# Embedding lookups, pairwise dot products and a three-layer MLP over 2048 rows

A Trainium2 kernel in raw Bass, and a series of changes to it. Each change is traced through the code, then its result is given.

The kernel runs 16 tiles of 128 batch rows, in four blocks of four tiles. GpSimd gathers rows of the 19 large tables into two `rows` buffers, while the seven small tables are looked up by one-hot matmuls into PSUM. The vector and tensor engines turn the gathered features into two `feats` buffers, the tensor engine's share by way of PSUM and the scalar engine; the tensor engine forms group products, the scalar engine reads out their diagonal blocks, and the vector engine packs 351 pair products per row. The tensor engine transposes the pairs into `mlp_a` and runs three layers through `mlp_b` and `mlp_a`, with ReLU on the scalar engine, and the sync engine stores each result. Every cross-engine order is a counted semaphore, and tile t+1's features and products are prepared during tile t's layers.

## The inputs

The reference program's inputs, by name, type and shape:

~~~text
r_dense_features: float32 [2048, 128]
ids: int32 [2048, 26]
tbl_0: float32 [12500, 128]
tbl_1: float32 [1250, 128]
tbl_2: float32 [1250, 128]
tbl_3: float32 [12500, 128]
tbl_4: float32 [125000, 128]
tbl_5: float32 [1250, 128]
tbl_6: float32 [1250, 128]
tbl_7: float32 [12500, 128]
tbl_8: float32 [12500, 128]
tbl_9: float32 [12500, 128]
tbl_10: float32 [1000, 128]
tbl_11: float32 [12500, 128]
tbl_12: float32 [12500, 128]
tbl_13: float32 [1000, 128]
tbl_14: float32 [1250, 128]
tbl_15: float32 [12500, 128]
tbl_16: float32 [1250, 128]
tbl_17: float32 [1000, 128]
tbl_18: float32 [1250, 128]
tbl_19: float32 [1000, 128]
tbl_20: float32 [1250, 128]
tbl_21: float32 [1000, 128]
tbl_22: float32 [1250, 128]
tbl_23: float32 [1000, 128]
tbl_24: float32 [1000, 128]
tbl_25: float32 [1250, 128]
W_top1: float32 [607, 512]
b_top1: float32 [512]
W_top2: float32 [512, 256]
b_top2: float32 [256]
W_top3: float32 [256, 1]
~~~

## The kernel

This version passes the check below.

~~~python
import numpy as np
import concourse.bass as bass
from concourse import mybir
from contextlib import ExitStack
F32 = mybir.dt.float32
F32R = mybir.dt.float32r
I32 = mybir.dt.int32
ALU = mybir.AluOpType
ACT = mybir.ActivationFunctionType
P = 128
D = 128
BATCH = 2048
TILES = BATCH // P
JT = 4
BLOCKS = TILES // JT
BS = JT * P
N_TABLES = 26
SMALL = (10, 13, 17, 19, 21, 23, 24)
LARGE = tuple(f for f in range(N_TABLES) if f not in SMALL)
SMALL_ROWS = 1000
CH = 8
CP = SMALL_ROWS // CH
NS, NG = len(SMALL), len(LARGE)
FIXED = 1 + NS
SLOTS = FIXED + NG
ORDER = (0,) + tuple(1 + f for f in SMALL) + tuple(1 + f for f in LARGE)
W = 32
GS = 4
GROUPS = P // GS
BANK = 512
GB = 4
BUF_BANKS = 2
BUF_GROUPS = GB * BUF_BANKS
BUFS = GROUPS // BUF_GROUPS
PAIRS = SLOTS * (SLOTS - 1) // 2
DELTAS = PAIRS // SLOTS
XW = SLOTS + DELTAS
PC = 3
PR = PAIRS // PC
H1, H2 = 512, 256
N1, N2 = H1 // P, H2 // P
VT = 15
TB = 4
TURNS = [(i, min(TB, NG - i)) for i in range(VT, NG, TB)]
TURNS_ALL = [(i, min(TB, NG - i)) for i in range(0, NG, TB)]
NT = len(TURNS)
NT_ALL = len(TURNS_ALL)
LOOKS = max(NT - 1, 1)
EVEN = (NS + 1) // 2
ODD = NS // 2
def uses(j, look_up=True):
    return j * (NT + 1 if look_up else NT_ALL)
START_USES = EVEN + NT_ALL
BLOCK_USES = uses(JT)
def tower_program(nc, gather_ids, small_ids, dense_cols, dense_rows, small_tables, large_tables,
                  w_pairs, w_dense, w_dense2, w2, w3, b1, b2, y):
    ctx = ExitStack()
    with ctx:
        def sb(name, shape, dt=F32):
            return ctx.enter_context(nc.sbuf_tensor(name, shape, dt))
        def sem(name):
            return ctx.enter_context(nc.semaphore(name))
        rows = [sb(f"rows{i}", [P, NG, D]) for i in range(2)]
        feats = [sb(f"feats{i}", [P, P * W]) for i in range(2)]
        fixed = sb("fixed", [P, FIXED, 2 * BS])
        onehot = [sb(f"onehot{i}", [CP, CH, BS], F32R) for i in range(2)]
        table_hi = sb("table_hi", [CP, NS, CH * D], F32R)
        table_lo = sb("table_lo", [CP, NS, CH * D], F32R)
        wanted = [sb(f"wanted{i}", [CP, BS], I32) for i in range(2)]
        row_no_i = sb("row_no_i", [CP, CH], I32)
        row_no = sb("row_no", [CP, CH])
        ids = [sb(f"ids{i}", [P, NG], I32) for i in range(JT)]
        ident = sb("ident", [P, P])
        diag = sb("diag", [P, SLOTS * GROUPS])
        table = sb("table", [P, W * XW])
        pairs = sb("pairs", [P, PAIRS])
        pairs_t = sb("pairs_t", [PR, PC * P])
        dense = [sb(f"dense{i}", [P, P]) for i in range(JT)]
        w1_sb = sb("w1_sb", [P, (PC + 1) * H1])
        w2_sb = sb("w2_sb", [P, N1 * H2])
        w3_sb = sb("w3_sb", [P, N2])
        b1_sb = sb("b1_sb", [P, N1])
        b2_sb = sb("b2_sb", [P, N2])
        h1 = sb("h1", [P, N1 * P])
        h2 = sb("h2", [P, N2 * P])
        y_sb = sb("y_sb", [1, 2 * P])
        turn = [ctx.enter_context(nc.psum_tensor(f"turn{i}", [P, BANK], F32)) for i in range(2)]
        prod = [ctx.enter_context(nc.psum_tensor(f"prod{i}", [P, BUF_BANKS * BANK], F32)) for i in range(2)]
        mlp_a = ctx.enter_context(nc.psum_tensor("mlp_a", [P, BANK], F32))
        mlp_b = ctx.enter_context(nc.psum_tensor("mlp_b", [P, BANK], F32))
        ids_in = [sem(f"ids_in{i}") for i in range(JT)]
        gather_begun = sem("gather_begun")
        gathered_v = [sem(f"gathered_v{i}") for i in range(2)]
        gathered_t = [sem(f"gathered_t{i}") for i in range(2)]
        turned_v = sem("turned_v")
        wanted_in = [sem(f"wanted_in{i}") for i in range(2)]
        raw_in = [sem(f"raw_in{k}") for k in range(NS)]
        dense_cols_in = sem("dense_cols_in")
        dense_in = [sem(f"dense_in{i}") for i in range(JT)]
        w_dense_in = sem("w_dense_in")
        w_in = sem("w_in")
        w1_ready = sem("w1_ready")
        ident_zero = sem("ident_zero")
        ident_ready = sem("ident_ready")
        row_no_made = sem("row_no_made")
        row_no_ready = sem("row_no_ready")
        pads_ready = sem("pads_ready")
        hi_ready = sem("hi_ready")
        lo_ready = sem("lo_ready")
        onehot_ready = sem("onehot_ready")
        turn_full = sem("turn_full")
        turn_read = sem("turn_read")
        look_full = sem("look_full")
        look_read = sem("look_read")
        fixed_placed = sem("fixed_placed")
        prod_full = sem("prod_full")
        prod_read = sem("prod_read")
        table_made = sem("table_made")
        table_wrapped = sem("table_wrapped")
        pairs_ready = sem("pairs_ready")
        pairs_turned = sem("pairs_turned")
        pairs_t_ready = sem("pairs_t_ready")
        l1_full = sem("l1_full")
        h1_ready = sem("h1_ready")
        l2_full = sem("l2_full")
        h2_ready = sem("h2_ready")
        l3_full = sem("l3_full")
        y_ready = sem("y_ready")
        y_stored = sem("y_stored")
        def feats_by_slot(i):
            return feats[i][:, :].rearrange("d (b w) -> d w b", w=W)
        block = ctx.enter_context(nc.Block())
        @block.sync
        def _(sp):
            def load_wanted(blk, k):
                v = NS * blk + k
                if not (isinstance(v, int) and v < 2):
                    sp.wait_ge(onehot_ready, v if k == 0 else v - 1)
                sp.dma_start(wanted[k % 2][:, :], small_ids[bass.ds(blk, 1), k, :].broadcast_to([CP, BS]))\
                    .then_inc(wanted_in[k % 2], 16)
            def store_result(t, j):
                sp.wait_ge(y_ready, t + 1)
                sp.dma_start(y[bass.ds(t, 1), :], y_sb[:, (j % 2) * P:(j % 2 + 1) * P]).then_inc(y_stored, 16)
            def load_table(k):
                sp.dma_start(fixed[0:CP, 1 + k, :], small_tables[k].rearrange("(p c) d -> p (c d)", c=CH))\
                    .then_inc(raw_in[k], 16)
            load_wanted(0, 0)
            load_table(0)
            load_wanted(0, 1)
            load_table(1)
            sp.dma_start(ids[1][:, :], gather_ids[1]).then_inc(ids_in[1], 16)
            load_table(2)
            load_table(3)
            for k in range(2, NS):
                load_wanted(0, k)
                if k + 2 < NS:
                    load_table(k + 2)
            load_wanted(1, 0)
            load_wanted(1, 1)
            def step_loads(b, j, more):
                if j < JT - 1:
                    for k in range(2 * j + 2, min(2 * j + 4, NS)):
                        load_wanted(b + 1, k)
                elif more:
                    load_wanted(b + 2, 0)
                    load_wanted(b + 2, 1)
                sp.wait_ge(l1_full, JT * b + j + 1)
                sp.dma_start(ids[j][:, :], gather_ids[bass.ds(JT * b + JT + j, 1)]
                             .rearrange("a p n -> (a p) n")).then_inc(ids_in[j], 16)
                sp.dma_start(dense[j][:, :], dense_rows[bass.ds(JT * b + JT + j, 1)]
                             .rearrange("a p n -> (a p) n")).then_inc(dense_in[j], 16)
                store_result(JT * b + j, j)
            def block_loads(b, more):
                sp.wait_ge(dense_cols_in, 16 * b + 16)
                sp.dma_start(fixed[:, 0, bass.ds(BS * ((b + 1) % 2), BS)], dense_cols[bass.ds(b + 1, 1)]
                             .rearrange("a p n -> (a p) n")).then_inc(dense_cols_in, 16)
                for j in range(JT):
                    step_loads(b, j, more)
            with sp.Fori(0, BLOCKS - 2) as b:
                block_loads(b, True)
            block_loads(BLOCKS - 2, False)
            for j in range(JT):
                store_result(JT * (BLOCKS - 1) + j, j)
            sp.wait_ge(y_stored, 16 * TILES)
        @block.gpsimd
        def _(gp):
            gp.iota(row_no_i[:, :], pattern=[[1, CH]], base=0, channel_multiplier=CH).then_inc(row_no_made, 1)
            gp.memset(ident[:, :], 0.0).then_inc(ident_zero, 1)
            def gather(j, ids_use):
                gp.wait_ge(ids_in[j], 16 * ids_use)
                gp.sem_inc(gather_begun, 1)
                for g in range(NG):
                    gp.indirect_dma_start(rows[j % 2][:, g, :], None, large_tables[g],
                                          bass.IndirectOffsetOnAxis(ap=ids[j][:, g:g + 1], axis=0))\
                        .then_inc((gathered_v if g < VT else gathered_t)[j % 2], 16)
            gather(0, 1)
            gp.wait_ge(ident_zero, 1)
            gp.affine_select(out=ident[:, :], in_=ident[:, :], compare_op=ALU.not_equal, fill=1.0,
                             base=0, pattern=[[-1, P]], channel_multiplier=1).then_inc(ident_ready, 1)
            gather(1, 1)
            def refill(b, i, turned_here=True):
                gp.wait_ge(turn_full, START_USES + BLOCK_USES * b + (-1 if not i else uses(i - 1) + NT if turned_here else NT_ALL))
                if turned_here:
                    gp.wait_ge(turned_v, JT * b + i + 1)
                gather((2 + i) % JT, b + 1 + (2 + i) // JT)
            with gp.Fori(0, BLOCKS - 1) as b:
                for i in range(JT):
                    refill(b, i)
            refill(BLOCKS - 1, 0)
            refill(BLOCKS - 1, 1, False)
        @block.scalar
        def _(act):
            def empty_features(i, banks, base, turns=TURNS):
                for n, (g, m) in enumerate(turns):
                    act.wait_ge(turn_full, base + n + 1)
                    nc.scalar.activation(feats_by_slot(i)[:, FIXED + g:FIXED + g + m, :],
                                         turn[(banks + n) % 2][:, 0:m * P].rearrange("d (f b) -> d f b", f=m),
                                         ACT.Copy).then_inc(turn_read, 1)
            def empty_even(k, half, bank, base):
                act.wait_ge(turn_full, base + 1)
                nc.scalar.activation(fixed[:, 1 + k, bass.ds(BS * half, BS)], turn[bank % 2][:, :], ACT.Copy)\
                    .then_inc(turn_read, 1)
            def empty_odd(k, half, full):
                act.wait_ge(look_full, full)
                nc.scalar.activation(fixed[:, 1 + k, bass.ds(BS * half, BS)], mlp_b[:, :], ACT.Copy)\
                    .then_inc(look_read, 1)
            def read_products(tile, i):
                act.wait_ge(prod_full, BUFS * tile + i + 1)
                for s in range(GS):
                    last = nc.scalar.activation(diag_part(diag, s, i), prod_part(prod[i % 2], s), ACT.Copy)
                last.then_inc(prod_read, 1)
            act.dma_start(ids[0][:, :], gather_ids[0]).then_inc(ids_in[0], 16)
            act.dma_start(fixed[:, 0, 0:BS], dense_cols[0]).then_inc(dense_cols_in, 16)
            for j in range(2, JT):
                act.dma_start(ids[j][:, :], gather_ids[j]).then_inc(ids_in[j], 16)
            def empty_first(k):
                if k % 2:
                    empty_odd(k, 0, k // 2 + 1)
                elif k < NS - 1:
                    empty_even(k, 0, k // 2 + START_USES % 2, k // 2)
                else:
                    empty_even(k, 0, 1, START_USES - 1)
            for k in range(NS):
                act.wait_ge(raw_in[k], 16)
                nc.scalar.activation(table_hi[:, k, :], fixed[0:CP, 1 + k, :], ACT.Copy).then_inc(hi_ready, 1)
                if k == 2:
                    act.dma_start(w1_sb[0:PR, 0:PC * H1].rearrange("p (c n) -> p c n", c=PC),
                                  w_pairs.rearrange("c p n -> p c n")).then_inc(w_in, 16)
                    act.dma_start(w1_sb[:, PC * H1:], w_dense).then_inc(w_dense_in, 16)
                    act.dma_start(table[:, 0:H1], w_dense2).then_inc(w_dense_in, 16)
                    act.dma_start(w2_sb[:, :].rearrange("p (c n) -> p c n", c=N1),
                                  w2.rearrange("(c p) n -> p c n", c=N1)).then_inc(w_in, 16)
                    act.dma_start(w3_sb[:, :], w3).then_inc(w_in, 16)
                    act.dma_start(b1_sb[:, :], b1).then_inc(w_in, 16)
                    act.dma_start(b2_sb[:, :], b2).then_inc(w_in, 16)
                    for j in range(JT):
                        act.dma_start(dense[j][:, :], dense_rows[j]).then_inc(dense_in[j], 16)
                if k:
                    empty_first(k - 1)
            act.wait_ge(pads_ready, 2)
            empty_features(0, EVEN - 1 + START_USES % 2, EVEN - 1, TURNS_ALL)
            empty_first(NS - 1)
            for i in range(BUFS):
                read_products(0, i)
            act.wait_ge(w_in, 5 * 16)
            def step(b, j, look_up, front):
                base = START_USES + BLOCK_USES * b + uses(j, look_up)
                bank = uses(j, look_up)
                t = JT * b + j
                if front:
                    empty_features((j + 1) % 2, bank, base, TURNS if look_up else TURNS_ALL)
                if look_up and not j:
                    empty_even(0, (b + 1) % 2, bank + NT, base + NT)
                if look_up and j:
                    empty_odd(2 * j - 1, (b + 1) % 2, ODD * (b + 1) + j)
                act.wait_ge(pairs_turned, t + 1)
                nc.scalar.activation(pairs_t[:, :], mlp_a[0:PR, 0:PC * P], ACT.Copy).then_inc(pairs_t_ready, 1)
                if look_up and j:
                    empty_even(2 * j, (b + 1) % 2, bank + NT, base + NT)
                act.wait_ge(l1_full, t + 1)
                for n in range(N1):
                    last = nc.scalar.activation(h1[:, n * P:(n + 1) * P], mlp_b[:, n * P:(n + 1) * P], ACT.Relu,
                                                bias=b1_sb[:, n:n + 1])
                last.then_inc(h1_ready, 1)
                if front:
                    read_products(t + 1, 0)
                    read_products(t + 1, 1)
                act.wait_ge(l2_full, t + 1)
                for n in range(N2):
                    last = nc.scalar.activation(h2[:, n * P:(n + 1) * P], mlp_a[:, n * P:(n + 1) * P], ACT.Relu,
                                                bias=b2_sb[:, n:n + 1])
                last.then_inc(h2_ready, 1)
                if front:
                    read_products(t + 1, 2)
                    read_products(t + 1, 3)
            with act.Fori(0, BLOCKS - 1) as b:
                for j in range(JT):
                    step(b, j, True, True)
            for j in range(JT):
                step(BLOCKS - 1, j, False, j < JT - 1)
        @block.vector
        def _(dve):
            def one_hot(k, cs, use):
                if cs[0] == 0:
                    dve.wait_ge(wanted_in[k % 2], 16 * use)
                for c in cs:
                    made = nc.vector.tensor_scalar(onehot[k % 2][:, c, :], wanted[k % 2][:, :], row_no[:, c:c + 1],
                                                   None, ALU.is_equal)
                if cs[-1] == CH - 1:
                    made.then_inc(onehot_ready, 1)
            def place_fixed(i, j, half):
                nc.vector.tensor_copy(feats_by_slot(i)[:, 0:FIXED, :],
                                      fixed[:, :, bass.ds(BS * half + j * P, P)]).then_inc(fixed_placed, 1)
            def turn_rows(i, arrivals):
                dve.wait_ge(gathered_v[i], 16 * VT * arrivals)
                for qb in range(P // W):
                    for qd in range(D // W):
                        last = nc.vector.transpose(
                            feats_by_slot(i)[W * qd:W * (qd + 1), FIXED:FIXED + VT, W * qb:W * (qb + 1)],
                            rows[i][W * qb:W * (qb + 1), 0:VT, W * qd:W * (qd + 1)])
                last.then_inc(turned_v, 1)
            def make_pairs(tile):
                dve.wait_ge(prod_read, BUFS * (tile + 1))
                nc.vector.transpose(table[:, :].rearrange("p (f g) -> p g f", g=XW)[:, 0:SLOTS, :],
                                    diag[:, :].rearrange("p (g n) -> p g n", n=GROUPS)).then_inc(table_made, 1)
                dve.wait_ge(table_made, tile + 1)
                rows_of = table[:, :].rearrange("p (f g) -> p f g", g=XW)[:, SLOTS - DELTAS:SLOTS, :]
                nc.vector.tensor_copy(rows_of[:, :, SLOTS:XW], rows_of[:, :, 0:DELTAS]).then_inc(table_wrapped, 1)
                dve.wait_ge(table_wrapped, tile + 1)
                if not (isinstance(tile, int) and tile == 0):
                    dve.wait_ge(pairs_turned, tile)
                nc.vector.tensor_copy(pairs[:, :].rearrange("p (f k) -> p f k", k=DELTAS),
                                      table[:, 1:1 + SLOTS * (XW + 1)]
                                      .rearrange("p (f g) -> p f g", g=XW + 1)[:, :, 0:DELTAS])\
                    .then_inc(pairs_ready, 1)
            dve.wait_ge(row_no_made, 1)
            nc.vector.tensor_copy(row_no[:, :], row_no_i[:, :]).then_inc(row_no_ready, 1)
            dve.wait_ge(row_no_ready, 1)
            for k in range(NS):
                if k >= 2:
                    if k % 2:
                        dve.wait_ge(look_full, k // 2)
                    else:
                        dve.wait_ge(turn_full, k // 2)
                one_hot(k, range(CH), k // 2 + 1)
                dve.wait_ge(hi_ready, k + 1)
                nc.vector.tensor_tensor(table_lo[:, k, :], fixed[0:CP, 1 + k, :],
                                        table_hi[:, k, :].bitcast(F32), ALU.subtract).then_inc(lo_ready, 1)
                if k == 0:
                    for i in range(2):
                        nc.vector.memset(feats[i][:, :].rearrange("d (b w) -> d b w", w=W)[:, :, SLOTS:W], 0.0)\
                            .then_inc(pads_ready, 1)
            dve.wait_ge(w_dense_in, 32)
            nc.vector.tensor_tensor(w1_sb[:, PC * H1:], w1_sb[:, PC * H1:], table[:, 0:H1], ALU.add)\
                .then_inc(w1_ready, 1)
            dve.wait_ge(turn_read, START_USES)
            dve.wait_ge(look_read, ODD)
            dve.wait_ge(dense_cols_in, 16)
            place_fixed(0, 0, 0)
            dve.sem_inc(turned_v, 1)
            one_hot(0, range(CH), EVEN + 1)
            make_pairs(0)
            def copy_result(t, j):
                dve.wait_ge(l3_full, t + 1)
                if j:
                    dve.wait_ge(y_stored, 16 * t)
                nc.vector.tensor_copy(y_sb[:, (j % 2) * P:(j % 2 + 1) * P], mlp_a[0:1, N2 * P:(N2 + 1) * P])\
                    .then_inc(y_ready, 1)
            def step(b, j, look_up, more, front):
                base = START_USES + BLOCK_USES * b
                t = JT * b + j
                even, odd = EVEN * (b + 1), ODD * (b + 1)
                if front:
                    if look_up:
                        turn_rows((j + 1) % 2, 2 * b + (j + 1) // 2 + 1)
                    if j < JT - 1:
                        place_fixed((j + 1) % 2, j + 1, b % 2)
                if look_up and j < JT - 1:
                    dve.wait_ge(look_full, odd + j)
                    one_hot(2 * j + 1, range(CH), odd + j + 1)
                    dve.wait_ge(turn_full, base + uses(j + 1))
                    one_hot(2 * j + 2, range(CH), even + j + 2)
                if front and j == JT - 1:
                    dve.wait_ge(turn_read, base + BLOCK_USES)
                    dve.wait_ge(look_read, ODD * (b + 2))
                    dve.wait_ge(dense_cols_in, 16 * (b + 2))
                    place_fixed((j + 1) % 2, 0, (b + 1) % 2)
                    if more:
                        one_hot(0, range(CH), even + EVEN + 1)
                copy_result(t, j)
                if front:
                    make_pairs(t + 1)
            with dve.Fori(0, BLOCKS - 2) as b:
                for j in range(JT):
                    step(b, j, True, True, True)
            for j in range(JT):
                step(BLOCKS - 2, j, True, False, True)
            for j in range(JT):
                step(BLOCKS - 1, j, False, False, j < JT - 1)
        @block.tensor
        def _(pe):
            def turn_bank(bank, filled):
                if not (isinstance(filled, int) and filled < 2):
                    pe.wait_ge(turn_read, filled - 1)
                return turn[bank % 2]
            def look_up_part(k, bank, chunks):
                for c in chunks:
                    for part in (table_hi, table_lo):
                        last = nc.tensor.matmul(bank[:, :], part[:, k, c * D:(c + 1) * D], onehot[k % 2][:, c, :],
                                                start=(c == 0 and part is table_hi),
                                                stop=(c == CH - 1 and part is table_lo))
                return last
            def look_up_even(k, ready, bank, filled):
                bank = turn_bank(bank, filled)
                pe.wait_ge(onehot_ready, ready)
                look_up_part(k, bank, range(CH)).then_inc(turn_full, 1)
            def turn_features(i, arrivals, bank, filled, turns=TURNS, odd=None, ready=0):
                if turns is TURNS_ALL:
                    pe.wait_ge(gathered_v[i], 16 * VT * arrivals)
                for n, (g, m) in enumerate(turns):
                    if g + m > VT >= g or n == 0 and g >= VT:
                        pe.wait_ge(gathered_t[i], 16 * (NG - VT) * arrivals)
                    to = turn_bank(bank + n, filled + n)
                    for f in range(m):
                        last = nc.tensor.transpose(to[:, f * P:(f + 1) * P], rows[i][:, g + f, :], ident[:, :])
                    last.then_inc(turn_full, 1)
                    if odd is not None and n < LOOKS:
                        if n == 0:
                            pe.wait_ge(onehot_ready, ready)
                        looked = look_up_part(odd, mlp_b, range(CH * n // LOOKS, CH * (n + 1) // LOOKS))
                        if n == LOOKS - 1:
                            looked.then_inc(look_full, 1)
            def products(tile, parity, i):
                n = BUFS * tile + i
                if not (isinstance(n, int) and n < 2):
                    pe.wait_ge(prod_read, n - 1)
                x = feats[parity]
                for g in range(BUF_GROUPS):
                    own = x[:, (i * BUF_GROUPS + g) * P:(i * BUF_GROUPS + g + 1) * P]
                    at = (g // GB) * BANK + (g % GB) * GS * SLOTS
                    last = nc.tensor.matmul(prod[i % 2][:, at:at + GS * SLOTS], own,
                                            own.rearrange("d (s w) -> d s w", w=W)[:, :, 0:SLOTS],
                                            start=True, stop=True)
                last.then_inc(prod_full, 1)
            for k in range(NS):
                if k == NS - 1:
                    pe.wait_ge(ident_ready, 1)
                    turn_features(0, 1, EVEN - 1 + START_USES % 2, EVEN - 1, TURNS_ALL)
                pe.wait_ge(lo_ready, k + 1)
                if k % 2:
                    if k > 1:
                        pe.wait_ge(look_read, k // 2)
                    pe.wait_ge(onehot_ready, k + 1)
                    look_up_part(k, mlp_b, range(CH)).then_inc(look_full, 1)
                elif k < NS - 1:
                    look_up_even(k, k + 1, k // 2 + START_USES % 2, k // 2)
                else:
                    look_up_even(k, k + 1, 1, START_USES - 1)
            pe.wait_ge(turn_read, START_USES)
            pe.wait_ge(fixed_placed, 1)
            for i in range(BUFS):
                products(0, 0, i)
            pe.wait_ge(w1_ready, 1)
            pe.wait_ge(w_in, 5 * 16)
            def step(b, j, look_up, front):
                base = START_USES + BLOCK_USES * b + uses(j, look_up)
                bank = uses(j, look_up)
                t = JT * b + j
                if front:
                    odd = 2 * j - 1 if look_up and j else None
                    turn_features((j + 1) % 2, 2 * b + (j + 1) // 2 + 1, bank, base, TURNS if look_up else TURNS_ALL, odd, NS * (b + 1) + 2 * j)
                if look_up and not j:
                    look_up_even(0, NS * (b + 1) + 1, bank + NT, base + NT)
                pe.wait_ge(pairs_ready, t + 1)
                for c in range(PC):
                    last = nc.tensor.transpose(mlp_a[0:PR, c * P:(c + 1) * P], pairs[:, c * PR:(c + 1) * PR],
                                               ident[:, :])
                last.then_inc(pairs_turned, 1)
                if look_up and j:
                    look_up_even(2 * j, NS * (b + 1) + 2 * j + 1, bank + NT, base + NT)
                pe.wait_ge(pairs_t_ready, t + 1)
                pe.wait_ge(dense_in[j], 16 * (b + 1))
                if look_up and j:
                    pe.wait_ge(look_read, ODD * (b + 1) + j)
                for n in range(N1):
                    for c in range(PC):
                        nc.tensor.matmul(mlp_b[:, n * P:(n + 1) * P], w1_sb[0:PR, c * H1 + n * P:c * H1 + (n + 1) * P],
                                         pairs_t[:, c * P:(c + 1) * P], start=(c == 0), stop=False)
                    last = nc.tensor.matmul(mlp_b[:, n * P:(n + 1) * P],
                                            w1_sb[:, PC * H1 + n * P:PC * H1 + (n + 1) * P],
                                            dense[j][:, :], start=False, stop=True)
                last.then_inc(l1_full, 1)
                if front:
                    if look_up:
                        pe.wait_ge(turned_v, t + 2)
                    pe.wait_ge(turn_read, base + (NT if look_up else NT_ALL))
                    pe.wait_ge(fixed_placed, t + 2)
                    products(t + 1, (j + 1) % 2, 0)
                    products(t + 1, (j + 1) % 2, 1)
                pe.wait_ge(h1_ready, t + 1)
                for n in range(N2):
                    for c in range(N1):
                        last = nc.tensor.matmul(mlp_a[:, n * P:(n + 1) * P],
                                                w2_sb[:, c * H2 + n * P:c * H2 + (n + 1) * P],
                                                h1[:, c * P:(c + 1) * P], start=(c == 0), stop=(c == N1 - 1))
                last.then_inc(l2_full, 1)
                if front:
                    products(t + 1, (j + 1) % 2, 2)
                    products(t + 1, (j + 1) % 2, 3)
                pe.wait_ge(h2_ready, t + 1)
                for c in range(N2):
                    last = nc.tensor.matmul(mlp_a[0:1, N2 * P:(N2 + 1) * P], w3_sb[:, c:c + 1],
                                            h2[:, c * P:(c + 1) * P], start=(c == 0), stop=(c == N2 - 1))
                last.then_inc(l3_full, 1)
            with pe.Fori(0, BLOCKS - 1) as b:
                for j in range(JT):
                    step(b, j, True, True)
            for j in range(JT):
                step(BLOCKS - 1, j, False, j < JT - 1)
def prod_part(buf, s):
    return buf[W * s:W * (s + 1), :].rearrange("p (k r) -> p k r", k=BUF_BANKS)[:, :, 0:GB * GS * SLOTS]\
        .rearrange("p k (g r) -> p k g r", g=GB)[:, :, :, s * SLOTS:(s + 1) * SLOTS]
def diag_part(diag, s, i):
    return diag[W * s:W * (s + 1), :].rearrange("p (f n) -> p n f", n=GROUPS)[
        :, i * BUF_GROUPS:(i + 1) * BUF_GROUPS, :].rearrange("p (k g) f -> p k g f", k=BUF_BANKS)
def kernel(**inputs):
    import concourse.bacc as bacc
    from concourse import mybir as _mybir
    from concourse.bass_utils import run_bass_kernel_spmd
    arr = {k: np.ascontiguousarray(v) for k, v in inputs.items()}
    ids, x, w1 = arr["ids"], arr["r_dense_features"], arr["W_top1"]
    by_column = ids.reshape(TILES, GS, GROUPS, N_TABLES).transpose(0, 2, 1, 3).reshape(TILES, P, N_TABLES)
    x_column = x.reshape(TILES, GS, GROUPS, D).transpose(0, 2, 1, 3).reshape(BLOCKS, BS, D)
    first = np.arange(SLOTS).repeat(DELTAS)
    second = (first + np.tile(np.arange(1, DELTAS + 1), SLOTS)) % SLOTS
    a, c = np.array(ORDER)[first], np.array(ORDER)[second]
    lo, hi = np.minimum(a, c), np.maximum(a, c)
    pair_row = D + lo * SLOTS - lo * (lo + 1) // 2 + hi - lo - 1
    feeds = {
        "gather_ids": by_column[:, :, list(LARGE)],
        "small_ids": by_column.reshape(BLOCKS, BS, N_TABLES)[:, :, list(SMALL)].transpose(0, 2, 1),
        "dense_cols": x_column.transpose(0, 2, 1),
        "dense_rows": x.reshape(TILES, P, D).transpose(0, 2, 1),
        **{f"tbl_{f}": arr[f"tbl_{f}"] for f in range(N_TABLES)},
        "w_pairs": w1[pair_row].reshape(PC, PR, H1),
        "w_dense": w1[:D],
        "w_dense2": w1[D + PAIRS:],
        "w2": arr["W_top2"],
        "w3": arr["W_top3"].reshape(N2, P).T,
        "b1": arr["b_top1"].reshape(N1, P).T,
        "b2": arr["b_top2"].reshape(N2, P).T,
    }
    feeds = {f"in_{k}": np.ascontiguousarray(v) for k, v in feeds.items()}
    nc = bacc.Bacc("TRN2", target_bir_lowering=False, num_devices=1)
    ap = {k: nc.dram_tensor(k, v.shape, _mybir.dt.from_np(v.dtype), kind="ExternalInput").ap()
          for k, v in feeds.items()}
    y = nc.dram_tensor("out_y", (TILES, P), F32, kind="ExternalOutput").ap()
    tower_program(nc, ap["in_gather_ids"], ap["in_small_ids"], ap["in_dense_cols"], ap["in_dense_rows"],
                  [ap[f"in_tbl_{f}"] for f in SMALL], [ap[f"in_tbl_{f}"] for f in LARGE],
                  ap["in_w_pairs"], ap["in_w_dense"], ap["in_w_dense2"], ap["in_w2"], ap["in_w3"],
                  ap["in_b1"], ap["in_b2"], y)
    r = run_bass_kernel_spmd(nc, [feeds], core_ids=[0])
    return r.results[0]["out_y"].reshape(BATCH, 1)
~~~

## The check

Each version is built for the chip and then run in the instruction-level simulator with its race detector on. The run must end, and the outputs must be finite and agree with the reference within bounds. A version can fail by a data race (a PSUM bank conflict among them), a semaphore race, a deadlock, NaN or inf, wrong values, a read of memory that it has not written, or a refusal by the build. The simulator fills memory that was never written with NaN and refuses most reads of bytes that still belong to an earlier tile.

## Change 1, to the kernel above

~~~diff
--- before.py
+++ after.py
@@ -49,7 +49,9 @@
 EVEN = (NS + 1) // 2
 ODD = NS // 2
 def uses(j, look_up=True):
-    return j * (NT + 1 if look_up else NT_ALL)
+    return j * (NT + 1 if look_up else NT)
+def turns_of(j, look_up):
+    return TURNS_ALL if not look_up and j == JT - 2 else TURNS
 START_USES = EVEN + NT_ALL
 BLOCK_USES = uses(JT)
 def tower_program(nc, gather_ids, small_ids, dense_cols, dense_rows, small_tables, large_tables,
@@ -198,15 +200,14 @@
             gp.affine_select(out=ident[:, :], in_=ident[:, :], compare_op=ALU.not_equal, fill=1.0,
                              base=0, pattern=[[-1, P]], channel_multiplier=1).then_inc(ident_ready, 1)
             gather(1, 1)
-            def refill(b, i, turned_here=True):
-                gp.wait_ge(turn_full, START_USES + BLOCK_USES * b + (-1 if not i else uses(i - 1) + NT if turned_here else NT_ALL))
-                if turned_here:
-                    gp.wait_ge(turned_v, JT * b + i + 1)
+            def refill(b, i, look_up=True):
+                gp.wait_ge(turn_full, START_USES + BLOCK_USES * b + (uses(i - 1, look_up) + NT if i else -1))
+                gp.wait_ge(turned_v, JT * b + i + 1)
                 gather((2 + i) % JT, b + 1 + (2 + i) // JT)
             with gp.Fori(0, BLOCKS - 1) as b:
                 for i in range(JT):
                     refill(b, i)
-            refill(BLOCKS - 1, 0)
+            refill(BLOCKS - 1, 0, False)
             refill(BLOCKS - 1, 1, False)
         @block.scalar
         def _(act):
@@ -268,7 +269,7 @@
                 bank = uses(j, look_up)
                 t = JT * b + j
                 if front:
-                    empty_features((j + 1) % 2, bank, base, TURNS if look_up else TURNS_ALL)
+                    empty_features((j + 1) % 2, bank, base, turns_of(j, look_up))
                 if look_up and not j:
                     empty_even(0, (b + 1) % 2, bank + NT, base + NT)
                 if look_up and j:
@@ -293,6 +294,11 @@
                 if front:
                     read_products(t + 1, 2)
                     read_products(t + 1, 3)
+                act.wait_ge(l3_full, t + 1)
+                if j:
+                    act.wait_ge(y_stored, 16 * t)
+                nc.scalar.activation(y_sb[:, (j % 2) * P:(j % 2 + 1) * P], mlp_a[0:1, PC * P:(PC + 1) * P],
+                                     ACT.Copy).then_inc(y_ready, 1)
             with act.Fori(0, BLOCKS - 1) as b:
                 for j in range(JT):
                     step(b, j, True, True)
@@ -359,44 +365,36 @@
             place_fixed(0, 0, 0)
             dve.sem_inc(turned_v, 1)
             one_hot(0, range(CH), EVEN + 1)
+            turn_rows(1, 1)
             make_pairs(0)
-            def copy_result(t, j):
-                dve.wait_ge(l3_full, t + 1)
-                if j:
-                    dve.wait_ge(y_stored, 16 * t)
-                nc.vector.tensor_copy(y_sb[:, (j % 2) * P:(j % 2 + 1) * P], mlp_a[0:1, N2 * P:(N2 + 1) * P])\
-                    .then_inc(y_ready, 1)
-            def step(b, j, look_up, more, front):
+            def step(b, j, look_up, more):
                 base = START_USES + BLOCK_USES * b
                 t = JT * b + j
                 even, odd = EVEN * (b + 1), ODD * (b + 1)
-                if front:
-                    if look_up:
-                        turn_rows((j + 1) % 2, 2 * b + (j + 1) // 2 + 1)
-                    if j < JT - 1:
-                        place_fixed((j + 1) % 2, j + 1, b % 2)
+                if j < JT - 1:
+                    place_fixed((j + 1) % 2, j + 1, b % 2)
                 if look_up and j < JT - 1:
                     dve.wait_ge(look_full, odd + j)
                     one_hot(2 * j + 1, range(CH), odd + j + 1)
                     dve.wait_ge(turn_full, base + uses(j + 1))
                     one_hot(2 * j + 2, range(CH), even + j + 2)
-                if front and j == JT - 1:
+                if j == JT - 1:
                     dve.wait_ge(turn_read, base + BLOCK_USES)
                     dve.wait_ge(look_read, ODD * (b + 2))
                     dve.wait_ge(dense_cols_in, 16 * (b + 2))
                     place_fixed((j + 1) % 2, 0, (b + 1) % 2)
                     if more:
                         one_hot(0, range(CH), even + EVEN + 1)
-                copy_result(t, j)
-                if front:
-                    make_pairs(t + 1)
+                if look_up or j < 1:
+                    turn_rows(j % 2, 2 * b + j // 2 + 2)
+                make_pairs(t + 1)
             with dve.Fori(0, BLOCKS - 2) as b:
                 for j in range(JT):
-                    step(b, j, True, True, True)
+                    step(b, j, True, True)
             for j in range(JT):
-                step(BLOCKS - 2, j, True, False, True)
-            for j in range(JT):
-                step(BLOCKS - 1, j, False, False, j < JT - 1)
+                step(BLOCKS - 2, j, True, False)
+            for j in range(JT - 1):
+                step(BLOCKS - 1, j, False, False)
         @block.tensor
         def _(pe):
             def turn_bank(bank, filled):
@@ -468,7 +466,7 @@
                 t = JT * b + j
                 if front:
                     odd = 2 * j - 1 if look_up and j else None
-                    turn_features((j + 1) % 2, 2 * b + (j + 1) // 2 + 1, bank, base, TURNS if look_up else TURNS_ALL, odd, NS * (b + 1) + 2 * j)
+                    turn_features((j + 1) % 2, 2 * b + (j + 1) // 2 + 1, bank, base, turns_of(j, look_up), odd, NS * (b + 1) + 2 * j)
                 if look_up and not j:
                     look_up_even(0, NS * (b + 1) + 1, bank + NT, base + NT)
                 pe.wait_ge(pairs_ready, t + 1)
@@ -491,9 +489,9 @@
                                             dense[j][:, :], start=False, stop=True)
                 last.then_inc(l1_full, 1)
                 if front:
-                    if look_up:
+                    if turns_of(j, look_up) is TURNS:
                         pe.wait_ge(turned_v, t + 2)
-                    pe.wait_ge(turn_read, base + (NT if look_up else NT_ALL))
+                    pe.wait_ge(turn_read, base + len(turns_of(j, look_up)))
                     pe.wait_ge(fixed_placed, t + 2)
                     products(t + 1, (j + 1) % 2, 0)
                     products(t + 1, (j + 1) % 2, 1)
@@ -509,7 +507,7 @@
                     products(t + 1, (j + 1) % 2, 3)
                 pe.wait_ge(h2_ready, t + 1)
                 for c in range(N2):
-                    last = nc.tensor.matmul(mlp_a[0:1, N2 * P:(N2 + 1) * P], w3_sb[:, c:c + 1],
+                    last = nc.tensor.matmul(mlp_a[0:1, PC * P:(PC + 1) * P], w3_sb[:, c:c + 1],
                                             h2[:, c * P:(c + 1) * P], start=(c == 0), stop=(c == N2 - 1))
                 last.then_inc(l3_full, 1)
             with pe.Fori(0, BLOCKS - 1) as b:
~~~

The result copy moves from the vector to the scalar engine, the layer-three output moves to column PC * P of mlp_a, and turn_rows runs one tile earlier, in the last block too. Two things are to be checked: whether the next tile's pair transposes leave the result in mlp_a intact until it is copied, and whether turn_rows writes feats only after products has read the older tile.

`mlp_a` is one bank of 512 columns. With `PR` 117, the pair transposes write partitions 0 to 116, columns 0 to 383; layer three and the scalar copy use partition 0, columns 384 to 511, so no byte is shared. Tile 1's transposes wait for `pairs_ready` 2. `make_pairs(1)` raises it after `prod_read` 8, which `read_products(1, 3)` gives, and in the scalar stream that read stands ahead of tile 0's copy. The tensor engine's `turn_read` wait in between is for 10, reached by step 0's `empty_features`, earlier still.

For `feats`, `turn_rows(j % 2, 2 * b + j // 2 + 2)` in step t overwrites tile t's buffer. `make_pairs(t)`, one step earlier, waits for `prod_read` 4(t+1), so all four `products` of tile t have finished. `turn_rows(1, 1)` fills a buffer no product has read. This place holds.

At `mlp_a`, nothing orders tile 0's copy against tile 1's transposes. The Trainium skill's page "PSUM — Partial Sum Buffer" counts disjoint columns of one bank and quadrant as a collision, in which the read mostly gets wrong data.

Verdict: it fails with a data race.

Result: the version failed with a data race.

~~~text
PsumBankConflict: PSUM bank conflict (core 0): PE WRITE(mlp_a) and the earlier Activation READ(mlp_a) both use PSUM bank 6, partitions 0-31, and nothing orders them: the earlier instruction is Activation instruction #76 and engine PE is only synchronized with Activation instructions through #75. Two engines may not access one 2048-byte PSUM bank within the same 32-partition quadrant at the same time, reads included and whether or not their bytes overlap (here partitions 0-0 on Activation and 0-116 on PE): the bank is one single-ported RAM per partition and the hardware does not arbitrate. On trn2 the NEFF runs to completion and NRT reports TRAINIUM_NC_ERROR_TYPE_PSUM_COLLISION (NRT_EXEC_COMPLETED_WITH_ERR, code 1004), a colliding read can return corrupted data and a colliding Activation or DVE write is mostly dropped; measured for every pairing of a PE write, an Activation read or write and a DVE read or write in one block, clean across quadrants and across banks. Order the two with a semaphore wait, or put them on different banks. (neuron-cc's scheduler fences such pairs, in a pass concourse does not run; Tile serializes the accesses to each PSUM bank.)
[cut]
~~~

## Change 2, to the kernel above

~~~diff
--- before.py
+++ after.py
@@ -49,7 +49,9 @@
 EVEN = (NS + 1) // 2
 ODD = NS // 2
 def uses(j, look_up=True):
-    return j * (NT + 1 if look_up else NT_ALL)
+    return j * (NT + 1 if look_up else NT)
+def turns_of(j, look_up):
+    return TURNS_ALL if not look_up and j == JT - 2 else TURNS
 START_USES = EVEN + NT_ALL
 BLOCK_USES = uses(JT)
 def tower_program(nc, gather_ids, small_ids, dense_cols, dense_rows, small_tables, large_tables,
@@ -198,15 +200,14 @@
             gp.affine_select(out=ident[:, :], in_=ident[:, :], compare_op=ALU.not_equal, fill=1.0,
                              base=0, pattern=[[-1, P]], channel_multiplier=1).then_inc(ident_ready, 1)
             gather(1, 1)
-            def refill(b, i, turned_here=True):
-                gp.wait_ge(turn_full, START_USES + BLOCK_USES * b + (-1 if not i else uses(i - 1) + NT if turned_here else NT_ALL))
-                if turned_here:
-                    gp.wait_ge(turned_v, JT * b + i + 1)
+            def refill(b, i, look_up=True):
+                gp.wait_ge(turn_full, START_USES + BLOCK_USES * b + (uses(i - 1, look_up) + NT if i else -1))
+                gp.wait_ge(turned_v, JT * b + i + 1)
                 gather((2 + i) % JT, b + 1 + (2 + i) // JT)
             with gp.Fori(0, BLOCKS - 1) as b:
                 for i in range(JT):
                     refill(b, i)
-            refill(BLOCKS - 1, 0)
+            refill(BLOCKS - 1, 0, False)
             refill(BLOCKS - 1, 1, False)
         @block.scalar
         def _(act):
@@ -268,7 +269,7 @@
                 bank = uses(j, look_up)
                 t = JT * b + j
                 if front:
-                    empty_features((j + 1) % 2, bank, base, TURNS if look_up else TURNS_ALL)
+                    empty_features((j + 1) % 2, bank, base, turns_of(j, look_up))
                 if look_up and not j:
                     empty_even(0, (b + 1) % 2, bank + NT, base + NT)
                 if look_up and j:
@@ -293,6 +294,11 @@
                 if front:
                     read_products(t + 1, 2)
                     read_products(t + 1, 3)
+                act.wait_ge(l3_full, t + 1)
+                if j:
+                    act.wait_ge(y_stored, 16 * t)
+                nc.scalar.activation(y_sb[:, (j % 2) * P:(j % 2 + 1) * P], mlp_a[0:1, N2 * P:(N2 + 1) * P],
+                                     ACT.Copy).then_inc(y_ready, 1)
             with act.Fori(0, BLOCKS - 1) as b:
                 for j in range(JT):
                     step(b, j, True, True)
@@ -359,44 +365,36 @@
             place_fixed(0, 0, 0)
             dve.sem_inc(turned_v, 1)
             one_hot(0, range(CH), EVEN + 1)
+            turn_rows(1, 1)
             make_pairs(0)
-            def copy_result(t, j):
-                dve.wait_ge(l3_full, t + 1)
-                if j:
-                    dve.wait_ge(y_stored, 16 * t)
-                nc.vector.tensor_copy(y_sb[:, (j % 2) * P:(j % 2 + 1) * P], mlp_a[0:1, N2 * P:(N2 + 1) * P])\
-                    .then_inc(y_ready, 1)
-            def step(b, j, look_up, more, front):
+            def step(b, j, look_up, more):
                 base = START_USES + BLOCK_USES * b
                 t = JT * b + j
                 even, odd = EVEN * (b + 1), ODD * (b + 1)
-                if front:
-                    if look_up:
-                        turn_rows((j + 1) % 2, 2 * b + (j + 1) // 2 + 1)
-                    if j < JT - 1:
-                        place_fixed((j + 1) % 2, j + 1, b % 2)
+                if j < JT - 1:
+                    place_fixed((j + 1) % 2, j + 1, b % 2)
                 if look_up and j < JT - 1:
                     dve.wait_ge(look_full, odd + j)
                     one_hot(2 * j + 1, range(CH), odd + j + 1)
                     dve.wait_ge(turn_full, base + uses(j + 1))
                     one_hot(2 * j + 2, range(CH), even + j + 2)
-                if front and j == JT - 1:
+                if j == JT - 1:
                     dve.wait_ge(turn_read, base + BLOCK_USES)
                     dve.wait_ge(look_read, ODD * (b + 2))
                     dve.wait_ge(dense_cols_in, 16 * (b + 2))
                     place_fixed((j + 1) % 2, 0, (b + 1) % 2)
                     if more:
                         one_hot(0, range(CH), even + EVEN + 1)
-                copy_result(t, j)
-                if front:
-                    make_pairs(t + 1)
+                if look_up or j < 1:
+                    turn_rows(j % 2, 2 * b + j // 2 + 2)
+                make_pairs(t + 1)
             with dve.Fori(0, BLOCKS - 2) as b:
                 for j in range(JT):
-                    step(b, j, True, True, True)
+                    step(b, j, True, True)
             for j in range(JT):
-                step(BLOCKS - 2, j, True, False, True)
-            for j in range(JT):
-                step(BLOCKS - 1, j, False, False, j < JT - 1)
+                step(BLOCKS - 2, j, True, False)
+            for j in range(JT - 1):
+                step(BLOCKS - 1, j, False, False)
         @block.tensor
         def _(pe):
             def turn_bank(bank, filled):
@@ -468,9 +466,11 @@
                 t = JT * b + j
                 if front:
                     odd = 2 * j - 1 if look_up and j else None
-                    turn_features((j + 1) % 2, 2 * b + (j + 1) // 2 + 1, bank, base, TURNS if look_up else TURNS_ALL, odd, NS * (b + 1) + 2 * j)
+                    turn_features((j + 1) % 2, 2 * b + (j + 1) // 2 + 1, bank, base, turns_of(j, look_up), odd, NS * (b + 1) + 2 * j)
                 if look_up and not j:
                     look_up_even(0, NS * (b + 1) + 1, bank + NT, base + NT)
+                if not (isinstance(t, int) and t == 0):
+                    pe.wait_ge(y_ready, t)
                 pe.wait_ge(pairs_ready, t + 1)
                 for c in range(PC):
                     last = nc.tensor.transpose(mlp_a[0:PR, c * P:(c + 1) * P], pairs[:, c * PR:(c + 1) * PR],
@@ -491,9 +491,9 @@
                                             dense[j][:, :], start=False, stop=True)
                 last.then_inc(l1_full, 1)
                 if front:
-                    if look_up:
+                    if turns_of(j, look_up) is TURNS:
                         pe.wait_ge(turned_v, t + 2)
-                    pe.wait_ge(turn_read, base + (NT if look_up else NT_ALL))
+                    pe.wait_ge(turn_read, base + len(turns_of(j, look_up)))
                     pe.wait_ge(fixed_placed, t + 2)
                     products(t + 1, (j + 1) % 2, 0)
                     products(t + 1, (j + 1) % 2, 1)
~~~

The result copy moves to the scalar engine, turn_rows runs one tile earlier, and the tensor engine waits on y_ready before its pair transposes. Two things are to be checked: whether that y_ready wait keeps the transposes off the result columns of mlp_a and can always be met, and whether the turn_full and turn_read counts in the last block match the turns turns_of gives.

Layer three writes columns 256 to 383 of `mlp_a`, and the pair transposes cover 0 to 383. The copy of tile t-1 raises `y_ready` to t on completion, and `pe.wait_ge(y_ready, t)` stands before tile t's transposes, so both the bytes and the bank are free. That copy needs `turn_full`, `look_full`, `prod_full` up to 4t+4 and `l3_full` t, all issued in tensor step t-1. Its `y_stored` wait concerns tile t-2, whose store needs `y_ready` t-1 and vector step t-2. Tensor step t-1 takes from the vector engine `pairs_ready` t, `turned_v` t+1 and its `onehot_ready` counts, all raised by the end of vector step t-2 (before the first step for t = 1), and `fixed_placed` t+1, placed in step t-1 before `make_pairs(t)`. None needs tile t's transposes, and at tile 0 the wait is for 0.

In the last block the bases are 33 + j: 33, 34 and 35. `turns_of` gives 1, 1 and 5 turns, so `turn_full` reaches 34, 35 and 40. `empty_features` drains the same lists, and `base + len(turns_of(j, look_up))` asks for 34, 35 and 40. Banks j + n run 0, 1, 0, 1, 0, 1, 0, following use 32 on bank 1. The orders on `feats` under the earlier `turn_rows` are the ones traced in change 1.

Verdict: it passes the check.

Result: the version passed the check.

## Change 3, on top of change 2

~~~diff
--- before.py
+++ after.py
@@ -39,7 +39,7 @@
 PR = PAIRS // PC
 H1, H2 = 512, 256
 N1, N2 = H1 // P, H2 // P
-VT = 15
+VT = 11
 TB = 4
 TURNS = [(i, min(TB, NG - i)) for i in range(VT, NG, TB)]
 TURNS_ALL = [(i, min(TB, NG - i)) for i in range(0, NG, TB)]
@@ -297,7 +297,7 @@
                 act.wait_ge(l3_full, t + 1)
                 if j:
                     act.wait_ge(y_stored, 16 * t)
-                nc.scalar.activation(y_sb[:, (j % 2) * P:(j % 2 + 1) * P], mlp_a[0:1, N2 * P:(N2 + 1) * P],
+                nc.scalar.activation(y_sb[:, (j % 2) * P:(j % 2 + 1) * P], mlp_a[0:1, PC * P:(PC + 1) * P],
                                      ACT.Copy).then_inc(y_ready, 1)
             with act.Fori(0, BLOCKS - 1) as b:
                 for j in range(JT):
@@ -509,7 +509,7 @@
                     products(t + 1, (j + 1) % 2, 3)
                 pe.wait_ge(h2_ready, t + 1)
                 for c in range(N2):
-                    last = nc.tensor.matmul(mlp_a[0:1, N2 * P:(N2 + 1) * P], w3_sb[:, c:c + 1],
+                    last = nc.tensor.matmul(mlp_a[0:1, PC * P:(PC + 1) * P], w3_sb[:, c:c + 1],
                                             h2[:, c * P:(c + 1) * P], start=(c == 0), stop=(c == N2 - 1))
                 last.then_inc(l3_full, 1)
             with pe.Fori(0, BLOCKS - 1) as b:
~~~

VT drops from 15 to 11, so the tensor engine turns more features per tile, and the layer-three result moves to column PC * P of mlp_a. Two things are to be checked: whether the turn bank parities and the turn_full and turn_read counts stay consistent with the new NT, and whether the gathered_v and gathered_t waits cover every row that turn_rows and turn_features read.

`TURNS` becomes (11, 4) and (15, 4), so `NT` is 2, `BLOCK_USES` is 12, and `START_USES` stays 9. Within a block, step j uses 3j and 3j+1 for features and 3j+2 for the even look-up; the parity alternates through 11, and 12 is even. The last start use is on bank 1 and the next on bank 0. In the last block the bases are 45, 47 and 49, with 2, 2 and 5 turns; the waits for `turn_read` 47, 49 and 54 match. `LOOKS` remains 1, so each odd look-up still raises `look_full` once.

Each gather adds 176 to `gathered_v` and 128 to `gathered_t`. `turn_rows` waits for `16 * VT * arrivals` and reads features 0 to 10. With `TURNS`, the first group (11, 4) satisfies 15 > 11 >= 11 and waits for `gathered_t` before feature 11; with `TURNS_ALL`, `gathered_v` is awaited first and (8, 4) satisfies 12 > 11 >= 8. `refill` waits for both readers, so no later gather fills these counts early.

Layer three and the copy both use columns 384 to 511, and `pe.wait_ge(y_ready, t)` keeps the next transposes after the copy.

Verdict: it passes the check.

Result: the version passed the check.
